# A change to a kernel

A Trainium2 kernel in Tile. Each change is traced through the code before it is run; then its result is given, and at the end why.

## The inputs

The reference program's inputs, by name, type and shape:

~~~text
x: float32 [32, 128, 128]
ctx_1024: float32 [32, 77, 128]
mask_Bx1xSxS2_ff1: float32 [32, 1, 128, 77]
L0_attn_Wq: float32 [128, 128]
L0_attn_Wk: float32 [128, 128]
L0_attn_Wv: float32 [128, 128]
L0_attn_Wo: float32 [128, 128]
L0_attn_gn_weight: float32 [128]
L0_attn_gn_bias: float32 [128]
L0_xattn_wq_w: float32 [128, 128]
L0_xattn_wq_b: float32 [128]
L0_xattn_wk_w: float32 [128, 128]
L0_xattn_wk_b: float32 [128]
L0_xattn_wv_w: float32 [128, 128]
L0_xattn_wv_b: float32 [128]
L0_xattn_wo_w: float32 [128, 128]
L0_xattn_wo_b: float32 [128]
L0_ffn_ln1_g: float32 [128]
L0_ffn_ln1_b: float32 [128]
L0_ffn_attn_w: float32 [128, 128]
L0_ffn_ln2_g: float32 [128]
L0_ffn_ln2_b: float32 [128]
L0_ffn_gate_w: float32 [8, 128]
L0_ffn_gate_proj: float32 [8, 512, 128]
L0_ffn_up_proj: float32 [8, 512, 128]
L0_ffn_down_proj: float32 [8, 128, 512]
L1_attn_W_write: float32 [128, 128]
L1_attn_W_read: float32 [128, 128]
L1_attn_decay: float32 []
L1_attn_log_alpha: float32 []
L1_xattn_Wq: float32 [128, 128]
L1_xattn_Wk: float32 [128, 128]
L1_xattn_Wv: float32 [128, 128]
L1_xattn_Wp: float32 [128, 128]
L1_xattn_bp: float32 [128]
L1_xattn_lq1: float32 [4]
L1_xattn_lk1: float32 [4]
L1_xattn_lq2: float32 [4]
L1_xattn_lk2: float32 [4]
L1_xattn_subln_w: float32 [8]
L1_ffn_Wg: float32 [8, 128]
L1_ffn_W1: float32 [8, 256, 128]
L1_ffn_W2: float32 [8, 128, 256]
L1_ffn_W3: float32 [8, 256, 128]
~~~

## The kernel

This version passes the check below. Parts that the changes do not touch are left out, as marked.

~~~python
import math
from contextlib import ExitStack
import numpy as np
import concourse.bass as bass
import concourse.tile as tile
from concourse import mybir
from concourse._compat import with_exitstack
F32 = mybir.dt.float32
I32 = mybir.dt.int32
U32 = mybir.dt.uint32
AF = mybir.ActivationFunctionType
ALU = mybir.AluOpType
AX = mybir.AxisListType
P = 128
B, S, D = 32, 128, 128
S2 = 77
G = 4
NG = B // G
NE = 8
CAP = B * S // NE
I0, I1 = 512, 256
NCH = 10
SPAD = NCH * P
STEPS = 16
DX = D + NE
HALF = 16
NT = 2 * HALF + NE - 1
WROW = 2 * I0 + (I0 // P) * D
EPS = 1e-5
NEG_INF = -1e9
LAMBDA_INIT = 0.8 - 0.6 * math.exp(-0.3 * 4)
WMATS = [
    "L0_attn_Wq", "L0_attn_Wk", "L0_attn_Wv", "L0_attn_Wo",
    "L0_xattn_wq_w", "L0_xattn_wk_w", "L0_xattn_wo_w", "L0_ffn_attn_w",
    "L1_attn_W_write", "L1_attn_W_read",
    "L1_xattn_Wq", "L1_xattn_Wk", "L1_xattn_Wp",
]
VECS = [
    "L0_attn_gn_weight", "L0_attn_gn_bias", "L0_xattn_wq_b", "L0_xattn_wk_b", "L0_xattn_wv_b",
    "L0_ffn_ln1_g", "L0_ffn_ln1_b", "L0_ffn_ln2_g", "L0_ffn_ln2_b",
    "subln", "decay", "log_alpha",
]
LAMS = ["L1_xattn_lq1", "L1_xattn_lk1", "L1_xattn_lq2", "L1_xattn_lk2"]
def first_head(c):
    return min(P * c // S2, 13)
def shape_constants():
    p = np.arange(P)
    cols = {}
    cols["ident"] = np.eye(P)
    cols["ones"] = np.ones((P, P))
    cols["before"] = (p[:, None] < p[None, :]) * 1.0
    cols["blk16"] = (p[:, None] // 16 == p[None, :] // 16) / 16.0
    cols["lag"] = np.maximum(p[None, :] - 1 - p[:, None], 0)
    cols["parity"] = np.broadcast_to(
        ((p[None, :] // 16) % 2 == np.arange(2)[:, None]).reshape(1, 2 * P), (P, 2 * P)
    )
    cols["qmask"] = (p[:, None] % 32) // 16 == np.arange(2)[None, :]
    cols["kmask0"] = ((p[:, None] % 32) // 8 == np.arange(4)[None, :]) / np.sqrt(8.0)
    cols["kmask1"] = ((p[:, None] % 32) // 4 == np.arange(8)[None, :]) * 0.5
    rows = p[:, None, None] + P * np.arange(NCH)[None, :, None]
    heads = np.array([first_head(c) for c in range(NCH)])[None, :, None] + np.arange(3)[None, None, :]
    cols["vmask"] = (rows // S2 == heads).reshape(P, NCH * 3)
    cols["iota8"] = np.broadcast_to(np.arange(NE)[None, :], (P, NE))
    cols["iota32"] = np.broadcast_to(np.arange(32)[None, :], (P, 32))
    cols["before16"] = (p[:, None] // 16 == p[None, :] // 16) & (p[:, None] < p[None, :])
    cols["lower16"] = (p[:, None] // 16 < p[None, :] // 16) / 16.0
    cols["tile_no"] = np.broadcast_to(np.arange(NT)[None, :], (P, NT))
    cols["quad"] = p[:, None] // 32 == np.arange(4)[None, :]
    cols["token"] = p[:, None] + P * (2 * np.arange(16)[None, None, :] + np.arange(2)[None, :, None]).reshape(1, B)
    cols["eps"] = np.full((P, 1), EPS)
    at, parts, n = {}, [], 0
    for name, v in cols.items():
        v = np.asarray(v, np.float32)
        at[name] = (n, n + v.shape[1])
        parts.append(v)
        n += v.shape[1]
    packed = np.ascontiguousarray(np.concatenate(parts, axis=1))
    gam = 1.0 - np.exp(np.linspace(math.log(1.0 / 32.0), math.log(1.0 / 512.0), 8)).astype(np.float32)
    lag = p[None, :] - p[:, None]
    dm = np.where(lag[:, None, :] >= 0, gam.astype(np.float64)[None, :, None] ** np.maximum(lag, 0)[:, None, :], 0.0)
    return packed, at, np.ascontiguousarray(dm.reshape(P, 8 * P).astype(np.float32))
def search_steps():
    steps = np.zeros((STEPS, 3), np.int64)
    for n in range(STEPS):
        sh = max(29 - 2 * n, 0)
        steps[n] = np.arange(1, 4) << sh
    return np.ascontiguousarray(np.broadcast_to(steps.reshape(1, -1), (P, 3 * STEPS)).astype(np.int32))
@with_exitstack
def kernel_body(ctx: ExitStack, tc: tile.TileContext, a: dict, at: dict):
    nc = tc.nc
    cp = ctx.enter_context(tc.tile_pool(name="const", bufs=1))
    st = ctx.enter_context(tc.tile_pool(name="stream", bufs=2))
    wk = ctx.enter_context(tc.tile_pool(name="work", bufs=2))
    sm = ctx.enter_context(tc.tile_pool(name="small", bufs=4))
    ps = ctx.enter_context(tc.tile_pool(name="ps", bufs=6, space=bass.MemoryType.PSUM))
    pa = ctx.enter_context(tc.tile_pool(name="pa", bufs=2, space=bass.MemoryType.PSUM))
    dr = ctx.enter_context(tc.tile_pool(name="dr", bufs=1, space=bass.MemoryType.DRAM))
    def bank(name):
        return ps.tile([P, 512], F32, tag="bank", name=name)
    def bank3(name):
        return bank(name).rearrange("p (b f) -> p b f", b=G)
    cst = cp.tile(list(a["consts"].shape), F32, name="cst")
    nc.sync.dma_start(cst, a["consts"])
    wm = cp.tile([P, len(WMATS), P], F32, name="wm")
    nc.sync.dma_start(wm, a["wmats"])
    vec = cp.tile([P, len(VECS)], F32, name="vec")
    nc.sync.dma_start(vec, a["vecs"])
    def c_(name):
        return cst[:, at[name][0] : at[name][1]]
    def w_(name):
        return wm[:, WMATS.index(name), :]
    def v_(name):
        i = VECS.index(name)
        return vec[:, i : i + 1]
    ident, ones = c_("ident"), c_("ones")
    dmat = cp.tile([P, 8, P], F32, name="dmat")
    wv = cp.tile([P, 16, 2, 8], F32, name="wv")
    rows = cp.tile([P, 2, P], F32, name="rows")
    lam_in = cp.tile([P, 4, 4], F32, name="lam_in")
    router = cp.tile([P, 2, NE], F32, name="router")
# ... lines 121 to 123 left out
    def load(g):
        xg = st.tile([P, G, D], F32, tag="xg", name=f"xg{g}")
        nc.sync.dma_start(xg, x_in[g])
        cT = st.tile([P, G, S2], F32, tag="cT", bufs=3, name=f"cT{g}")
        nc.sync.dma_start(cT, a["ctxT"][:, g * G : (g + 1) * G, :])
        mk = st.tile([P, G, S2], F32, tag="mk", name=f"mk{g}")
        nc.sync.dma_start(mk, a["mask"][g * G : (g + 1) * G].rearrange("b s k -> s b k"))
        loaded[g] = (xg, cT, mk)
# ... lines 132 to 139 left out
    xslot = [dr.tile([NT * P, D], F32, name=f"xslot{i}") for i in halves]
    yslot = [dr.tile([NT * P, D], F32, name=f"yslot{i}") for i in halves]
    accrow = dr.tile([NG, P, G, D], F32, name="accrow")
    vrow = dr.tile([NG, P, G, NCH * 27], F32, name="vrow")
    zero = cp.tile([P, G, D], F32, name="zero")
    nc.gpsimd.memset(zero, 0.0)
    cleared = []
    for i in halves:
        done = []
        for j in range(0, NT, G):
            n = min(G, NT - j)
            done.append(nc.sync.dma_start(xslot[i][j * P : (j + n) * P, :].rearrange("(j p) d -> p j d", p=P), zero[:, :n, :]))
        cleared.append(done)
    pick = [cp.tile([P, 2, NE, HALF], F32, name=f"pick{i}") for i in halves]
    share = [cp.tile([P, HALF, 2], F32, name=f"share{i}") for i in halves]
    place = [cp.tile([P, 2, HALF], I32, name=f"place{i}") for i in halves]
    which = [cp.tile([P, NT], I32, name=f"which{i}") for i in halves]
    score = cp.tile([P, 2, NE, B // 2], F32, name="score")
    xrow = dr.tile([B * S, DX], F32, name="xrow")
    total = dr.tile([B * S, D], F32, name="total")
    slots = dr.tile([NE * CAP], I32, name="slots")
    steps = cp.tile([P, STEPS, 3], I32, name="steps")
    nc.sync.dma_start(steps, a["steps"].rearrange("p (n k) -> p n k", k=3))
    gam = cp.tile([P, 1], F32, name="gam")
    nc.scalar.activation(gam, v_("decay"), AF.Sigmoid)
    lgam = cp.tile([P, 1], F32, name="lgam")
    nc.scalar.activation(lgam, gam, AF.Ln)
    mem = cp.tile([P, P], F32, name="mem")
    nc.scalar.activation(mem, c_("lag"), AF.Exp, scale=lgam)
    nc.vector.tensor_mul(mem, mem, c_("before"))
    alpha = cp.tile([P, 1], F32, name="alpha")
    nc.scalar.activation(alpha, v_("log_alpha"), AF.Exp)
    lprod = cp.tile([P, 2, 4], F32, name="lprod")
    lpair = lam_in.rearrange("p (m t) j -> p m t j", t=2)
    nc.vector.tensor_mul(lprod, lpair[:, :, 0, :], lpair[:, :, 1, :])
    lsum = cp.tile([P, 2], F32, name="lsum")
    nc.vector.tensor_reduce(lsum, lprod, AX.X, ALU.add)
    lexp = cp.tile([P, 2], F32, name="lexp")
    nc.scalar.activation(lexp, lsum, AF.Exp)
    lam = cp.tile([P, 1], F32, name="lam")
    nc.vector.tensor_scalar(lam, lexp[:, 0:1], lexp[:, 1:2], LAMBDA_INIT, ALU.subtract, ALU.add)
    subw = cp.tile([P, 1], F32, name="subw")
    nc.vector.tensor_scalar(subw, v_("subln"), 1.0 - LAMBDA_INIT, None, ALU.mult)
    def rsqrt(var, n, name):
        r = sm.tile([P, n], F32, tag=f"rs{n}", name=name)
        nc.scalar.activation(r, var, AF.Sqrt, bias=c_("eps"))
        nc.vector.reciprocal(r, r)
        return r
    def layernorm(out, x, name, apply="vector"):
        bs = sm.tile([P, G, 6], F32, tag="bst", name=f"bs_{name}")
        mv = sm.tile([P, G, 2], F32, tag="bmv", name=f"mv_{name}")
        for b in range(G):
            nc.vector.bn_stats(bs[:, b, :], x[:, b, :])
            nc.vector.bn_aggr(mv[:, b, :], bs[:, b, :])
        r = rsqrt(mv[:, :, 1], G, f"r_{name}")
        if apply == "scalar":
            nb = sm.tile([P, G], F32, tag="lnb", name=f"nb_{name}")
            nc.vector.scalar_tensor_tensor(nb, mv[:, :, 0], -1.0, r, ALU.mult, ALU.mult)
            for b in range(G):
                nc.scalar.activation(out[:, b, :], x[:, b, :], AF.Identity, bias=nb[:, b : b + 1], scale=r[:, b : b + 1])
            return
        for b in range(G):
            nc.vector.tensor_scalar(
                out[:, b, :], x[:, b, :], mv[:, b, 0:1], r[:, b : b + 1], ALU.subtract, ALU.mult
            )
    def transposed(x, name, scale=None, bias=None, out=None, width=D):
        pt = bank3(f"pt_{name}")
        for b in range(G):
            nc.tensor.transpose(pt[:, b, :], x[:, b, :width], ident)
        if out is None:
            out = wk.tile([P, G, S], F32, tag="xT", bufs=3, name=f"xT_{name}")
        if scale is None and bias is None:
            nc.scalar.copy(out, pt)
        else:
            nc.scalar.activation(
                out, pt, AF.Identity, bias=0.0 if bias is None else bias, scale=1.0 if scale is None else scale
            )
        return out
    def per_tile(xT, weight, name):
        po = bank3(f"po_{name}")
        for b in range(G):
            nc.tensor.matmul(po[:, b, :], lhsT=xT[:, b, :], rhs=weight, start=True, stop=True)
        return po
    def new_x(name, tag="xn", bufs=3):
        return st.tile([P, G, D], F32, tag=tag, bufs=bufs, name=name)
    def pre(name):
        return st.tile([P, G, D], F32, tag="pre", bufs=2, name=name)
    def retention(g):
# ... lines 228 to 232 left out
        qT = wk.tile([P, G, S], F32, tag="qT", name="rqT")
        nc.scalar.copy(qT, pq.rearrange("p (b s) -> p b s", b=G))
        pk = bank("pk")
        nc.tensor.matmul(pk, lhsT=w_("L0_attn_Wk"), rhs=xT, start=True, stop=True)
        kT = wk.tile([P, G, S], F32, tag="qT", name="rkT")
        nc.scalar.copy(kT, pk.rearrange("p (b s) -> p b s", b=G))
        pv = per_tile(xT3, w_("L0_attn_Wv"), "rv")
        par = c_("parity").rearrange("p (t f) -> p t f", t=2)
        py = pa.tile([P, G, S], F32, tag="acc", name="py")
        for b0 in range(0, G, 2):
            vz = wk.tile([P, 2, 2, D], F32, tag="vz", name="vz")
# ... lines 244 to 247 left out
            qm = wk.tile([P, 2, 2, S], F32, tag="qm", name="qm")
            nc.gpsimd.tensor_tensor(
                qm,
                qT[:, b0 : b0 + 2, :].unsqueeze(2).broadcast_to([P, 2, 2, S]),
                c_("qmask").unsqueeze(1).unsqueeze(3).broadcast_to([P, 2, 2, S]),
                ALU.mult,
            )
            rts = []
            for p in range(4):
# ... lines 257 to 262 left out
                rt = wk.tile([P, 2, 2, S], F32, tag="t2", bufs=6, name="rt")
# ... lines 264 to 278 left out
        bs = sm.tile([P, G, 6], F32, tag="bst", name="gn_bs")
        mv = sm.tile([P, G, 2], F32, tag="bmv", name="gn_mv")
# ... lines 281 to 284 left out
        nc.tensor.matmul(
            pm[:, : 2 * G], lhsT=c_("blk16"), rhs=mv.rearrange("p b t -> p (b t)"), start=True, stop=True
        )
        gm = sm.tile([P, G, 2], F32, tag="gm", name="gm")
        nc.vector.tensor_copy(gm, pm[:, : 2 * G].rearrange("p (b t) -> p b t", t=2))
        dv = sm.tile([P, G], F32, tag="dv", name="dv")
        nc.vector.tensor_sub(dv, mv[:, :, 0], gm[:, :, 0])
        nc.vector.tensor_mul(dv, dv, dv)
        pd2 = bank("gn_pd")
        nc.tensor.matmul(pd2[:, :G], lhsT=c_("blk16"), rhs=dv, start=True, stop=True)
        var = sm.tile([P, G], F32, tag="var", name="gvar")
        nc.vector.tensor_add(var, pd2[:, :G], gm[:, :, 1])
        r = rsqrt(var, G, "gn_r")
        sc = sm.tile([P, G], F32, tag="gsc", name="gsc")
        nc.vector.tensor_scalar(sc, r, v_("L0_attn_gn_weight"), None, ALU.mult)
        bi = sm.tile([P, G], F32, tag="gbi", name="gbi")
        nc.vector.tensor_mul(bi, gm[:, :, 0], sc)
        nc.vector.tensor_scalar(bi, bi, -1.0, v_("L0_attn_gn_bias"), ALU.mult, ALU.add)
        yn = wk.tile([P, G, S], F32, tag="xT", bufs=3, name="yn")
        for b in range(G):
            nc.scalar.activation(yn[:, b, :], py[:, b, :], AF.Identity, bias=bi[:, b : b + 1], scale=sc[:, b : b + 1])
        po = per_tile(yn, w_("L0_attn_Wo"), "ro")
        y = pre("ry")
# ... lines 308 to 311 left out
    def values(g, rep, b):
# ... lines 313 to 323 left out
        vc = st.tile([P, 2, NCH * 3, 9], F32, tag="vc", bufs=5, name="vc")
        nc.vector.tensor_mul(
            vc[:, :, :, 0:8].rearrange("p l r d -> p r l d"),
            pv[:, : 48 * NCH].rearrange("p (r l d) -> p r l d", l=2, d=8),
            c_("vmask").unsqueeze(2).unsqueeze(3).broadcast_to([P, NCH * 3, 2, 8]),
        )
        nc.gpsimd.tensor_copy(vc[:, :, :, 8], c_("vmask").unsqueeze(1).broadcast_to([P, 2, NCH * 3]))
        nc.sync.dma_start(vrow[g, :, b, :].rearrange("p (r d) -> p r d", d=9), vc[:, 1])
        return vc[:, 0]
    def attend(prob, vc, name):
        pT = wk.tile([P, NCH, S], F32, tag="pT", name=f"pT_{name}")
        for c0 in range(0, NCH, 4):
# ... lines 336 to 341 left out
            else:
                nc.scalar.copy(pT[:, c0 : c0 + n, :], pt[:, :n, :])
        po = pa.tile([P, 512], F32, tag="acc", name=f"pav_{name}")
        po = po[:, :144].rearrange("p (h d) -> p h d", d=9)
# ... lines 346 to 356 left out
    def new_prob(name):
        pr = wk.tile([P, SPAD], F32, tag="prob", name=name)
        nc.gpsimd.memset(pr[:, 16 * S2 :], 0.0)
        return pr, pr[:, : 16 * S2].rearrange("p (h k) -> p h k", k=S2)
    def cross0(g, x1, vcs):
# ... lines 362 to 365 left out
        qT = wk.tile([P, G, S], F32, tag="qT", name="cqT")
        nc.scalar.activation(
            qT, pq.rearrange("p (b s) -> p b s", b=G), AF.Identity, bias=v_("L0_xattn_wq_b")
        )
        pk = bank("cpk")[:, : G * S2]
        nc.tensor.matmul(pk, lhsT=w_("L0_xattn_wk_w"), rhs=cT.rearrange("p b k -> p (b k)"), start=True, stop=True)
        kT = wk.tile([P, G, S2], F32, tag="ckT", name="ckT")
        nc.scalar.activation(kT, pk.rearrange("p (b k) -> p b k", b=G), AF.Identity, bias=v_("L0_xattn_wk_b"))
        og = wk.tile([P, G, 16, 8], F32, tag="og", bufs=1, name="og0")
        def weights(b):
            km = wk.tile([P, 4, S2], F32, tag="km", name="km0")
            nc.gpsimd.tensor_tensor(
                km,
                kT[:, b, :].unsqueeze(1).broadcast_to([P, 4, S2]),
                c_("kmask0").unsqueeze(2).broadcast_to([P, 4, S2]),
                ALU.mult,
            )
            pr, ph = new_prob("prob0")
# ... lines 384 to 390 left out
            z = wk.tile([P, 16, S2], F32, tag="pT", name="z")
            nc.vector.tensor_scalar(z, ph, 0.0, NEG_INF, ALU.is_equal, ALU.mult)
            nc.gpsimd.tensor_tensor(ph, ph, z, ALU.add)
            mx = sm.tile([P, 16], F32, tag="mx", name="mx0")
            nc.vector.tensor_reduce(mx, ph, AX.X, ALU.max)
            nc.gpsimd.tensor_tensor(ph, ph, mx.unsqueeze(2).broadcast_to([P, 16, S2]), ALU.subtract)
            nc.scalar.activation(ph, ph, AF.Exp)
            return pr
        def reads(b, pr):
            po = attend(pr, vcs[b], "c0")
            rd = sm.tile([P, 16], F32, tag="rd", name="rd0")
            nc.vector.reciprocal(rd, po[:, :, 8])
            nc.vector.tensor_mul(og[:, b, :, :], po[:, :, 0:8], rd.unsqueeze(2).broadcast_to([P, 16, 8]))
        pr = weights(0)
# ... lines 405 to 409 left out
        yield
        oT = transposed(og.rearrange("p b h d -> p b (h d)"), "c0o", bias=v_("L0_xattn_wv_b"))
        po = per_tile(oT, w_("L0_xattn_wo_w"), "c0")
        xb = pre("c0xb")
        nc.gpsimd.tensor_tensor(xb, x1, rows[:, 0, :].unsqueeze(1).broadcast_to([P, G, D]), ALU.add)
        nc.vector.tensor_add(xb, po, xb)
        x2 = new_x(f"x2_{g}", tag="x2", bufs=2)
# ... lines 417 to 420 left out
    def route(g, x2):
        half, at0 = divmod(g * G, HALF)
        z = new_x("z1")
        layernorm(z, x2, "ln1")
        zT = transposed(z, "ln1", scale=v_("L0_ffn_ln1_g"), bias=v_("L0_ffn_ln1_b"))
        po = per_tile(zT, w_("L0_ffn_attn_w"), "fa")
        h = pre("fh")
        nc.vector.tensor_add(h, po, x2)
        z2 = st.tile([P, G, D], F32, tag="z2", bufs=HALF // G, name=f"z2_{g}")
        layernorm(z2, h, "ln2")
        z2s[g] = z2
        tT = transposed(z2, "ln2", scale=v_("L0_ffn_ln2_g"), bias=v_("L0_ffn_ln2_b"))
        nc.gpsimd.tensor_tensor(h, x2, h, ALU.add)
        nc.sync.dma_start(accrow[g], h)
        pl = bank("pl")[:, : G * NE].rearrange("p (b e) -> p b e", e=NE)
        for b in range(G):
            nc.tensor.matmul(pl[:, b, :], lhsT=tT[:, b, :], rhs=router[:, 0, :], start=True, stop=True)
        lg = sm.tile([P, G, NE], F32, tag="lg", name="lg")
        nc.vector.tensor_copy(lg, pl)
        tv = sm.tile([P, G, NE], F32, tag="tv", name="tv")
        ti = sm.tile([P, G, NE], U32, tag="ti", name="ti")
# ... lines 442 to 444 left out
        tf = sm.tile([P, G, 2], F32, tag="tf", name="tf")
# ... lines 446 to 449 left out
        dn = sm.tile([P, G], F32, tag="dn", name="dn")
        nc.vector.tensor_add(dn, ew[:, :, 0], ew[:, :, 1])
        nc.vector.reciprocal(dn, dn)
        nc.vector.tensor_mul(ew, ew, dn.unsqueeze(2).broadcast_to([P, G, 2]))
        for k in range(2):
            nc.vector.tensor_tensor(
                pick[half][:, k, :, at0 : at0 + G],
                c_("iota8").unsqueeze(2).broadcast_to([P, NE, G]),
                tf[:, :, k].unsqueeze(1).broadcast_to([P, NE, G]),
                ALU.is_equal,
            )
    def dispatch(half):
        sel = wk.tile([P, NE, HALF], F32, tag="sel", bufs=1, name="sel")
# ... lines 463 to 465 left out
        rank = wk.tile([P, P], F32, tag="rank", bufs=1, name="rank")
        nc.vector.tensor_tensor_scan(rank, ones, pt, 0.0, ALU.mult, ALU.add)
        tot = rank[:, P - 1 : P]
        po = bank("p_count")
        nc.tensor.matmul(po[:, 0:1], lhsT=c_("before16"), rhs=tot, start=True, stop=True)
        nc.tensor.matmul(po[:, 1:2], lhsT=c_("blk16"), rhs=tot, start=True, stop=True)
        full = sm.tile([P, 1], I32, tag="full", bufs=1, name="full")
        nc.vector.tensor_scalar(full, po[:, 1:2], 16.0, 127.0, ALU.mult, ALU.add)
        nc.vector.tensor_scalar(full, full, 7, None, ALU.arith_shift_right)
        tiles = sm.tile([P, 1], F32, tag="tiles", bufs=1, name="tiles")
        nc.vector.tensor_copy(tiles, full)
        nc.tensor.matmul(po[:, 2:3], lhsT=c_("lower16"), rhs=tiles, start=True, stop=True)
        first_tile = sm.tile([P, 1], F32, tag="ftile", bufs=1, name="ftile")
        nc.vector.tensor_copy(first_tile, po[:, 2:3])
        off = sm.tile([P, 1], F32, tag="off", bufs=1, name="off")
        nc.vector.tensor_scalar(off, first_tile, float(P), po[:, 0:1], ALU.mult, ALU.add)
        nc.vector.tensor_scalar(rank, rank, off, -1.0, ALU.add, ALU.add)
        pp = bank("pt_rank")[:, :P]
# ... lines 484 to 489 left out
        last_tile = sm.tile([P, 1], F32, tag="ltile", bufs=1, name="ltile")
        nc.vector.tensor_add(last_tile, first_tile, tiles)
        past = sm.tile([P, NT], F32, tag="past", bufs=1, name="past")
        nc.vector.tensor_scalar(past, c_("tile_no"), last_tile, P / 16.0, ALU.is_ge, ALU.mult)
        pw = bank("p_which")[:, :NT]
        nc.tensor.matmul(pw, lhsT=ones, rhs=past, start=True, stop=True)
        nc.vector.tensor_scalar(which[half], pw, float(P * (NE - 1)), c_("token")[:, 0:1], ALU.min, ALU.add)
        for b in range(HALF):
            for k in range(2):
                put = nc.gpsimd.indirect_dma_start(
                    out=xslot[half],
                    out_offset=bass.IndirectOffsetOnAxis(ap=place[half][:, k, b : b + 1].bitcast(U32), axis=0),
                    in_=z2s[(half * HALF + b) // G][:, b % G, :],
                    in_offset=None,
                )
                after(put, cleared[half])
                for other in sent[half]:
                    tc.declare_no_dep(put.ins, other.ins, reason="no two choices share a slot")
                sent[half].append(put)
            if b % 4 == 3:
                yield
    def sorted_experts(half):
        yield from dispatch(half)
        done = []
        for j0 in range(0, NT, G):
            n = min(G, NT - j0)
            xs = wk.tile([P, G, D], F32, tag="xs", bufs=2, name="xs0")
            get = nc.sync.dma_start(xs[:, :n, :], xslot[half][j0 * P : (j0 + n) * P, :].rearrange("(j p) d -> p j d", p=P))
            after(get, sent[half])
            pt = bank3("pt_xs")
            for j in range(n):
                nc.tensor.transpose(pt[:, j, :], xs[:, j, :], ident)
            xT = wk.tile([P, G, S], F32, tag="tT", bufs=2, name="tT0")
            nc.scalar.activation(
                xT[:, :n, :], pt[:, :n, :], AF.Identity, bias=v_("L0_ffn_ln2_b"), scale=v_("L0_ffn_ln2_g")
            )
            pd = pa.tile([P, G, D], F32, tag="acc", name="pd")
            for j in range(n):
                w = wk.tile([P, WROW], F32, tag="wt", bufs=3, name="wt")
                nc.gpsimd.indirect_dma_start(
                    out=w,
                    out_offset=None,
                    in_=table,
                    in_offset=bass.IndirectOffsetOnAxis(ap=which[half][:, j0 + j : j0 + j + 1].bitcast(U32), axis=0),
                )
                pg, pu = bank("pg"), bank("pu")
                for i, po in enumerate((pg, pu)):
                    for c in range(I0 // P):
                        cs = slice(c * P, (c + 1) * P)
                        nc.tensor.matmul(
                            po[:, cs], lhsT=w[:, i * I0 + c * P : i * I0 + (c + 1) * P], rhs=xT[:, j, :], start=True, stop=True
                        )
                sg = wk.tile([P, I0], F32, tag="t2", bufs=6, name="sg")
                nc.scalar.activation(sg, pg, AF.Silu)
                nc.vector.tensor_mul(sg, sg, pu)
                for c in range(I0 // P):
                    nc.tensor.matmul(
                        pd[:, j, :],
                        lhsT=sg[:, c * P : (c + 1) * P],
                        rhs=w[:, 2 * I0 + c * D : 2 * I0 + (c + 1) * D],
                        start=(c == 0),
                        stop=(c == I0 // P - 1),
                    )
                if j % 2:
                    yield
            y = wk.tile([P, G, D], F32, tag="ye", bufs=3, name="y0")
            nc.scalar.copy(y[:, :n, :], pd[:, :n, :])
            nc.sync.dma_start(yslot[half][j0 * P : (j0 + n) * P, :].rearrange("(j p) d -> p j d", p=P), y[:, :n, :])
    def combined(g):
        half, at0 = divmod(g * G, HALF)
        acc = st.tile([P, G, D], F32, tag="facc", bufs=2, name="facc")
        nc.sync.dma_start(acc, accrow[g])
        for b in range(G):
            both = wk.tile([P, 2, D], F32, tag="two", bufs=4, name="two")
            for k in range(2):
                nc.gpsimd.indirect_dma_start(
                    out=both[:, k, :],
                    out_offset=None,
                    in_=yslot[half],
                    in_offset=bass.IndirectOffsetOnAxis(ap=place[half][:, k, at0 + b : at0 + b + 1].bitcast(U32), axis=0),
                )
            for k in range(2):
                nc.vector.scalar_tensor_tensor(
                    acc[:, b, :], both[:, k, :], share[half][:, at0 + b, k : k + 1], acc[:, b, :], ALU.mult, ALU.add
                )
        x3 = new_x(f"x3_{g}", tag="x3", bufs=2)
        layernorm(x3, acc, "l0f")
        return x3
    def memory(g, x3):
        xT = wk.tile([P, G, S + 1], F32, tag="xTm", bufs=1, name="xTm")
        nc.gpsimd.memset(xT[:, :, 0:1], 0.0)
        transposed(x3, "mem", out=xT[:, :, 1:])
        pv = per_tile(xT[:, :, 1:], w_("L1_attn_W_write"), "mv")
        v = wk.tile([P, G, D], F32, tag="t2", bufs=6, name="mval")
        nc.scalar.copy(v, pv)
        pm = bank3("pm")
        for b in range(G):
            nc.tensor.matmul(pm[:, b, :], lhsT=xT[:, b, 0:S], rhs=xT[:, b, 1:], start=True, stop=True)
        am = wk.tile([P, G, S], F32, tag="t2", bufs=6, name="am")
        nc.vector.tensor_mul(am, pm, mem.unsqueeze(1).broadcast_to([P, G, S]))
        pr = bank3("pr")
        for b in range(G):
            nc.tensor.matmul(pr[:, b, :], lhsT=v[:, b, :], rhs=am[:, b, :], start=True, stop=True)
        rT = wk.tile([P, G, S], F32, tag="xT", bufs=3, name="rT")
        nc.scalar.copy(rT, pr)
        po = per_tile(rT, w_("L1_attn_W_read"), "mr")
        y = pre("my")
        nc.gpsimd.tensor_tensor(y, x3, x3, ALU.add)
        nc.vector.scalar_tensor_tensor(y, po, alpha, y, ALU.mult, ALU.add)
        x4 = new_x(f"x4_{g}")
        layernorm(x4, y, "l1a")
        return x4
    def cross1(g, x4, vcs, cT):
# ... lines 603 to 605 left out
        qT = wk.tile([P, G, S], F32, tag="qT", name="dqT")
        nc.scalar.copy(qT, pq.rearrange("p (b s) -> p b s", b=G))
        pk = bank("dpk")[:, : G * S2]
        nc.tensor.matmul(pk, lhsT=w_("L1_xattn_Wk"), rhs=cT.rearrange("p b k -> p (b k)"), start=True, stop=True)
        kT = wk.tile([P, G, S2], F32, tag="ckT", name="dkT")
        nc.scalar.copy(kT, pk.rearrange("p (b k) -> p b k", b=G))
        og = wk.tile([P, G, 16, 8], F32, tag="og", bufs=1, name="og1")
        kms = {}
        def weights(b, m):
            if m == 0:
                kms[b] = wk.tile([P, 8, S2], F32, tag="km", name="km1")
                nc.gpsimd.tensor_tensor(
                    kms[b],
                    kT[:, b, :].unsqueeze(1).broadcast_to([P, 8, S2]),
                    c_("kmask1").unsqueeze(2).broadcast_to([P, 8, S2]),
                    ALU.mult,
                )
            pr, ph = new_prob(f"prob{m + 1}")
            mx = sm.tile([P, 16], F32, tag="mx", name="mx1")
# ... lines 625 to 636 left out
        def reads(b, m, pr):
            po = attend(pr, vcs[:, b], f"c1{m}")
            rd = sm.tile([P, 16], F32, tag="rd", name="rd1")
            nc.vector.reciprocal(rd, po[:, :, 8])
            wide_rd = rd.unsqueeze(2).broadcast_to([P, 16, 8])
            if m == 0:
                nc.vector.tensor_mul(og[:, b, :, :], po[:, :, 0:8], wide_rd)
            else:
                nc.vector.tensor_scalar(rd, rd, lam, None, ALU.mult)
                a2 = wk.tile([P, 16, 8], F32, tag="a2", name="a2")
                nc.vector.tensor_mul(a2, po[:, :, 0:8], wide_rd)
                nc.gpsimd.tensor_tensor(og[:, b, :, :], og[:, b, :, :], a2, ALU.subtract)
        steps = [(b, m) for b in range(G) for m in range(2)]
        pr = weights(*steps[0])
# ... lines 651 to 657 left out
        sq = wk.tile([P, G * 16, 8], F32, tag="t2", bufs=6, name="sq")
        ogf = og.rearrange("p b h d -> p (b h) d")
        nc.scalar.activation(sq, ogf, AF.Square)
        ms = sm.tile([P, G * 16], F32, tag="ms", name="ms")
        nc.vector.tensor_reduce(ms, sq, AX.X, ALU.add)
        nc.vector.tensor_scalar(ms, ms, 1.0 / 8.0, None, ALU.mult)
        r = rsqrt(ms, G * 16, "rms")
        nc.gpsimd.tensor_tensor(ogf, ogf, r.unsqueeze(2).broadcast_to([P, G * 16, 8]), ALU.mult)
        oT = transposed(og.rearrange("p b h d -> p b (h d)"), "c1o", scale=subw)
        po = per_tile(oT, w_("L1_xattn_Wp"), "c1")
        xb = pre("c1xb")
        nc.gpsimd.tensor_tensor(xb, x4, rows[:, 1, :].unsqueeze(1).broadcast_to([P, G, D]), ALU.add)
        nc.vector.tensor_add(xb, po, xb)
        both = st.tile([P, G, DX], F32, tag="x5", bufs=2, name="x5")
# ... lines 672 to 686 left out
    def small(shape, dtype, name, bufs=1):
        return tk.tile(shape, dtype, tag=name, bufs=bufs, name=name)
    def summed(lhsT, x, n, name):
        pt = bank(f"tot_{name}")[:, :n]
        nc.tensor.matmul(pt, lhsT=lhsT, rhs=x, start=True, stop=True)
        return pt
    def choose():
# ... lines 694 to 696 left out
        sT = wk.tile([P, 2 * P], F32, tag="qT", name="sT")
        nc.vector.tensor_copy(sT, pt[:, 0:2, :].rearrange("p j s -> p (j s)"))
        enough = CAP / 16 - 1 / 32
        def count(out, op, scalar, total):
            nc.vector.tensor_scalar(out, sT, scalar, None, op, ALU.add, accum_out=total)
        hit = wk.tile([P, 2 * P], F32, tag="qm", name="hit")
        c0 = small([P, 1], F32, "c0")
        count(hit, ALU.is_ge, 0.0, c0)
        tot = summed(c_("blk16"), c0, 1, "sign")
        key = small([P, 1], I32, "key")
        nc.vector.tensor_scalar(key, tot, enough, -1.0, ALU.is_lt, ALU.mult)
        cand = small([P, 3], I32, "cand", 2)
        nc.vector.tensor_tensor(cand, steps[:, 0, :], key.broadcast_to([P, 3]), ALU.bitwise_xor)
        for n in range(STEPS):
            sh, k = max(29 - 2 * n, 0), 3 if n < STEPS - 1 else 1
            cnt = small([P, 3], F32, "cnt", 2)
            for i in range(k):
                count(hit, ALU.is_ge, cand[:, i : i + 1].bitcast(F32), cnt[:, i : i + 1])
            tot = summed(c_("blk16"), cnt[:, :k], k, "bits")
            gain = small([P, 3], F32, "gain", 2)
            nc.vector.tensor_scalar(gain[:, :k], tot, enough, float(1 << sh), ALU.is_ge, ALU.mult)
            up = small([P, 1], I32, "up", 2)
            with nc.allow_low_precision(reason="sums of a few powers of two"):
# ... lines 720 to 727 left out
        above = wk.tile([P, 2 * P], F32, tag="qT", name="above")
        same = wk.tile([P, 2 * P], F32, tag="qm", name="same")
        cc = small([P, 2], F32, "cc")
        count(above, ALU.is_gt, least, cc[:, 0:1])
        count(same, ALU.is_equal, least, cc[:, 1:2])
        need = small([P, 1], F32, "need")
        nc.vector.tensor_scalar(need, summed(c_("blk16"), cc[:, 0:1], 1, "above"), -16.0, float(CAP), ALU.mult, ALU.add)
        off = small([P, 2], F32, "off")
        nc.vector.tensor_copy(off, summed(c_("before16"), cc, 2, "off"))
        ra = wk.tile([P, 2 * P], F32, tag="vz", name="ra")
        rs = wk.tile([P, 2 * P], F32, tag="vz", name="rs")
        one = wk.tile([P, 2 * P], F32, tag="t2", bufs=6, name="one")
        nc.gpsimd.memset(one, 1.0)
        nc.vector.tensor_tensor_scan(ra, one, above, 0.0, ALU.mult, ALU.add)
        nc.vector.tensor_tensor_scan(rs, one, same, 0.0, ALU.mult, ALU.add)
        keep = small([P, 2 * P], F32, "keep")
        nc.vector.tensor_scalar(keep, rs, off[:, 1:2], need, ALU.add, ALU.is_le)
# ... lines 745 to 753 left out
    def strength(taken):
# ... lines 755 to 761 left out
        dg = small([NE, NE], F32, "dg")
        nc.vector.tensor_scalar(dg, ident[:NE, :NE], t8, -1.0, ALU.mult, ALU.mult)
        pb = bank("pb2")[:, :NE]
        nc.tensor.matmul(pb, lhsT=ones[:NE, :], rhs=dg, start=True, stop=True)
# ... lines 766 to 769 left out
        for j in range(2):
            nc.gpsimd.tensor_tensor(w[:, j], score[:, j], wide, ALU.add)
        nc.scalar.activation(w, w, AF.Exp)
        nc.gpsimd.tensor_tensor(w, w, taken, ALU.mult)
        part = small([P, NE], F32, "part", 2)
        nc.vector.tensor_reduce(part, w.rearrange("p j e i -> p e j i"), AX.XY, ALU.add)
        inv = small([P, NE], F32, "inv")
        nc.vector.reciprocal(inv, summed(ones, part, NE, "sum"))
        return ntop, inv
    def gathered(place):
        H = B // 2
# ... lines 781 to 787 left out
        nc.vector.tensor_scalar(lo, pi, 15, None, ALU.bitwise_and)
        token = c_("token").rearrange("p (j i) -> p j i", j=2)
        index = []
        for q in range(2):
            es = slice(4 * q, 4 * q + 4)
            po = bank("pslot")[:, :64]
            for j in range(2):
                ol = wk.tile([P, H, 4, 16], F32, tag="pT", bufs=2, name="ol")
                nc.vector.tensor_tensor(
                    ol.rearrange("p i e x -> p e i x"),
                    lo[:, j, es, :].unsqueeze(3).broadcast_to([P, 4, H, 16]),
                    c_("iota32")[:, :16].unsqueeze(1).unsqueeze(1).broadcast_to([P, 4, H, 16]),
                    ALU.is_equal,
                )
                flat = ol.rearrange("p i e x -> p i (e x)")
                nc.gpsimd.tensor_tensor(flat, flat, token[:, j, :].unsqueeze(2).broadcast_to([P, H, 64]), ALU.mult)
                for k in range(2):
                    ks = slice(k * H // 2, (k + 1) * H // 2)
                    oh = wk.tile([P, H // 2, 4, 32], F32, tag="prob", bufs=2, name="oh")
                    nc.vector.tensor_tensor(
                        oh.rearrange("p i e x -> p e i x"),
                        hi[:, j, es, ks].unsqueeze(3).broadcast_to([P, 4, H // 2, 32]),
                        c_("iota32").unsqueeze(1).unsqueeze(1).broadcast_to([P, 4, H // 2, 32]),
                        ALU.is_equal,
                    )
# ... lines 813 to 821 left out
            nc.vector.tensor_tensor(
                own, po.rearrange("p (e x) -> p e x", e=4), c_("quad").unsqueeze(2).broadcast_to([P, 4, 16]), ALU.mult
            )
            ids = small([P, 16], I32, "ids", 2)
            with nc.allow_low_precision(reason="one term is a whole number and the others are zero"):
                nc.vector.tensor_reduce(ids, own.rearrange("p e x -> p x e"), AX.X, ALU.add)
            part = slots[4 * q * CAP : 4 * (q + 1) * CAP]
            nc.sync.dma_start(part.rearrange("(p x) -> p x", x=16), ids)
            ix = small([P, 4, 4], I32, "ix", 2)
            nc.sync.dma_start(ix, part.rearrange("(e p t) -> p e t", e=4, t=4))
            index.append(ix)
        return index, taken
    def moe1(index, taken):
        nh = I1 // P
        wts = []
        for e in range(0, NE, 2):
            w = wk.tile([P, 2, 2 * I1 + nh * D], F32, tag="wt", bufs=3, name="wt1")
            nc.sync.dma_start(w, a["experts1"][e : e + 2].rearrange("e p w -> p e w"))
            wts += [w[:, 0], w[:, 1]]
        rows_of = []
        for e in range(NE):
            xs = st.tile([P, 4, DX], F32, tag="vc", bufs=5, name="xs")
            rows_of.append(xs)
        def fetch(e):
            for t in range(4):
                nc.gpsimd.indirect_dma_start(
                    out=rows_of[e][:, t, :],
                    out_offset=None,
                    in_=xrow,
                    in_offset=bass.IndirectOffsetOnAxis(ap=index[e // 4][:, e % 4, t : t + 1].bitcast(U32), axis=0),
                )
        for e in range(NE):
            fetch(e)
        ntop, inv = strength(taken)
        before = []
        for e in range(NE):
            xs = rows_of[e]
            tT = wk.tile([P, G, S], F32, tag="xT", bufs=3, name="tT1")
            transposed(xs, "x5b", out=tT, width=D)
            gate = small([P, 4], F32, "gate", 2)
            nc.scalar.activation(gate, xs[:, :, D + e], AF.Exp, bias=ntop[:, e : e + 1])
            nc.vector.tensor_scalar(gate, gate, inv[:, e : e + 1], None, ALU.mult)
            hts = []
            for c in range(I1 // P):
                pg = bank("pg")
                nc.tensor.matmul(pg, lhsT=wts[e][:, c * P : (c + 1) * P], rhs=tT.rearrange("p b s -> p (b s)"), start=True, stop=True)
                pu = bank("pu")
                nc.tensor.matmul(pu, lhsT=wts[e][:, I1 + c * P : I1 + (c + 1) * P], rhs=tT.rearrange("p b s -> p (b s)"), start=True, stop=True)
                sg = wk.tile([P, G * S], F32, tag="t2", bufs=6, name="sg1")
                nc.scalar.activation(sg, pg, AF.Silu)
                nc.vector.tensor_mul(sg, sg, pu)
                hts.append(sg)
            pd = pa.tile([P, G, D], F32, tag="acc", name="pd1")
            for t in range(4):
                for c in range(I1 // P):
                    nc.tensor.matmul(
                        pd[:, t, :], lhsT=hts[c][:, t * S : (t + 1) * S], rhs=wts[e][:, 2 * I1 + c * D : 2 * I1 + (c + 1) * D],
                        start=(c == 0), stop=(c == I1 // P - 1),
                    )
            ye = wk.tile([P, G, D], F32, tag="ye", bufs=3, name="ye")
            nc.vector.tensor_tensor(ye, pd, gate.unsqueeze(2).broadcast_to([P, 4, D]), ALU.mult)
            now = []
            for t in range(4):
                add = nc.gpsimd.indirect_dma_start(
                    out=total,
                    out_offset=bass.IndirectOffsetOnAxis(ap=index[e // 4][:, e % 4, t : t + 1].bitcast(U32), axis=0),
                    in_=ye[:, t, :],
                    in_offset=None,
                    compute_op=ALU.add,
                )
                after(add, before)
                for other in now:
                    tc.declare_no_dep(add.ins, other.ins, reason="rows of one expert differ")
                now.append(add)
            before = now
        for g in range(NG):
            yg = pre("ysum")
            get = nc.sync.dma_start(yg, total[g * G * S : (g + 1) * G * S, :].rearrange("(b s) d -> s b d", s=S))
            after(get, before)
            y = new_x(f"out_{g}")
            layernorm(y, yg, "l1f", apply="scalar")
            nc.sync.dma_start(x_out[g], y)
    def after(inst, others):
        for other in others:
            tc.add_manual_dep(
                inst.ins, other.ins.name, mybir.DependencyInfo(mybir.DependencyClass.Sync, mybir.DependencyReason.DATA)
            )
    def load_context(g):
        cT = st.tile([P, G, S2], F32, tag="cT", bufs=3, name=f"cTb{g}")
        nc.sync.dma_start(cT, a["ctxT"][:, g * G : (g + 1) * G, :])
        vc = st.tile([P, G, NCH * 3, 9], F32, tag="vc1", bufs=2, name="vc1")
        nc.sync.dma_start(vc, vrow[g].rearrange("p b (r d) -> p b r d", d=9))
        return vc, cT
    def first(g):
        if g + 1 < NG:
            load(g + 1)
        cT = loaded[g][1]
        x1 = retention(g)
        yield
        rep = wk.tile([P, G, 3, S2], F32, tag="rep", bufs=1, name="rep")
        nc.gpsimd.tensor_copy(rep, cT.unsqueeze(2).broadcast_to([P, G, 3, S2]))
        x2 = yield from cross0(g, x1, [values(g, rep, b) for b in range(G)])
        yield
        route(g, x2)
    context = {}
    def last(g):
        x3 = combined(g)
        yield
        x4 = memory(g, x3)
        yield
        vc, cT = context.pop(g)
        if g + 1 < NG:
            context[g + 1] = load_context(g + 1)
        yield from cross1(g, x4, vc, cT)
    def chain(stage, groups):
        for g in groups:
            yield from stage(g)
            yield
    def weave(*streams):
        streams = list(streams)
        while streams:
            for s in list(streams):
                if next(s, streams) is streams:
                    streams.remove(s)
# ... lines 946 to 951 left out
    tk = ctx.enter_context(tc.tile_pool(name="topk", bufs=1))
    index, taken = gathered(choose())
    moe1(index, taken)
def laid_out(i):
# ... lines 956 to 961 left out
    named = dict(i, subln=np.tile(i["L1_xattn_subln_w"], 16))
# ... lines 963 to 968 left out
    d["router"] = np.stack([i["L0_ffn_gate_w"].T, i["L1_ffn_Wg"].T], axis=1)
    for layer, (gate, up, down) in enumerate(
        (("L0_ffn_gate_proj", "L0_ffn_up_proj", "L0_ffn_down_proj"), ("L1_ffn_W1", "L1_ffn_W3", "L1_ffn_W2"))
    ):
        w = i[down]
        w = np.transpose(w.reshape(NE, D, w.shape[2] // P, P), (0, 3, 2, 1)).reshape(NE, P, -1)
        d[f"experts{layer}"] = np.concatenate([np.transpose(i[gate], (0, 2, 1)), np.transpose(i[up], (0, 2, 1)), w], axis=2)
    d["consts"], d["dmat"], d["steps"] = packed, dmat, search_steps()
    return {k: np.ascontiguousarray(v) for k, v in d.items()}, at
def kernel(**inputs):
# ... lines 979 to 983 left out
    for name, v in data.items():
        arrays[f"in_{name}"] = v
        aps[name] = nc.dram_tensor(f"in_{name}", v.shape, mybir.dt.from_np(v.dtype), kind="ExternalInput").ap()
    aps["out"] = nc.dram_tensor("out_0", (B * S, D), F32, kind="ExternalOutput").ap()
# ... lines 988 to 992 left out
~~~

## The check

Each version is built for the chip and then run in the instruction-level simulator with its race detector on. The run must end, and the outputs must be finite and agree with the reference within bounds. A version can fail by a data race, a semaphore race, a deadlock, NaN or inf, wrong values, a read of memory that it has not written, or a refusal by the build. The simulator fills memory that was never written with NaN and refuses most reads of bytes that still belong to an earlier tile. Tile gives a tile its slot at its first write; tiles of one tag take their slots in the order in which the code first writes them, while other ready work may be reordered; a deadlock over slots is found when the kernel is built. The race detector takes semaphore waits and drains, with what follows from them, as order. Queue order serves between TensorE's matmuls and transposes, except in the row-tile case below; on another engine it does not order a compute instruction's write after an earlier compute instruction's read, whatever the distance. It also counts as data races, when nothing orders them, two engines on one PSUM bank and 32-partition quadrant, reads included; two matmuls from different row tiles of one tiling mode into one bank and quadrant; and two Pool instructions in which different Q7 cores both read or both write the same 16 partitions, the cores being counted from each operand's start partition. A wait on an engine's compute instruction covers its earlier compute instructions. Most reads of SBUF or PSUM bytes last written under another tensor's name are refused, padding included.

## Change 1, to the kernel above

~~~diff
--- before.py
+++ after.py
@@ -182,8 +182,7 @@
     nc.vector.tensor_scalar(subw, v_("subln"), 1.0 - LAMBDA_INIT, None, ALU.mult)
     def rsqrt(var, n, name):
         r = sm.tile([P, n], F32, tag=f"rs{n}", name=name)
-        nc.scalar.activation(r, var, AF.Sqrt, bias=c_("eps"))
-        nc.vector.reciprocal(r, r)
+        nc.gpsimd.tensor_scalar(r, var, EPS, -0.5, ALU.add, ALU.pow)
         return r
     def layernorm(out, x, name, apply="vector"):
         bs = sm.tile([P, G, 6], F32, tag="bst", name=f"bs_{name}")
@@ -540,7 +539,8 @@
                             po[:, cs], lhsT=w[:, i * I0 + c * P : i * I0 + (c + 1) * P], rhs=xT[:, j, :], start=True, stop=True
                         )
                 sg = wk.tile([P, I0], F32, tag="t2", bufs=6, name="sg")
-                nc.scalar.activation(sg, pg, AF.Silu)
+                nc.scalar.activation(sg, pg, AF.Tanh, scale=0.5)
+                nc.vector.scalar_tensor_tensor(sg, sg, 1.0, pg, ALU.add, ALU.mult)
                 nc.vector.tensor_mul(sg, sg, pu)
                 for c in range(I0 // P):
                     nc.tensor.matmul(
@@ -553,7 +553,7 @@
                 if j % 2:
                     yield
             y = wk.tile([P, G, D], F32, tag="ye", bufs=3, name="y0")
-            nc.scalar.copy(y[:, :n, :], pd[:, :n, :])
+            nc.scalar.mul(y[:, :n, :], pd[:, :n, :], 0.5)
             nc.sync.dma_start(yslot[half][j0 * P : (j0 + n) * P, :].rearrange("(j p) d -> p j d", p=P), y[:, :n, :])
     def combined(g):
         half, at0 = divmod(g * G, HALF)
@@ -860,7 +860,7 @@
             transposed(xs, "x5b", out=tT, width=D)
             gate = small([P, 4], F32, "gate", 2)
             nc.scalar.activation(gate, xs[:, :, D + e], AF.Exp, bias=ntop[:, e : e + 1])
-            nc.vector.tensor_scalar(gate, gate, inv[:, e : e + 1], None, ALU.mult)
+            nc.vector.tensor_scalar(gate, gate, inv[:, e : e + 1], 0.5, ALU.mult, ALU.mult)
             hts = []
             for c in range(I1 // P):
                 pg = bank("pg")
@@ -868,7 +868,8 @@
                 pu = bank("pu")
                 nc.tensor.matmul(pu, lhsT=wts[e][:, I1 + c * P : I1 + (c + 1) * P], rhs=tT.rearrange("p b s -> p (b s)"), start=True, stop=True)
                 sg = wk.tile([P, G * S], F32, tag="t2", bufs=6, name="sg1")
-                nc.scalar.activation(sg, pg, AF.Silu)
+                nc.scalar.activation(sg, pg, AF.Tanh, scale=0.5)
+                nc.vector.scalar_tensor_tensor(sg, sg, 1.0, pg, ALU.add, ALU.mult)
                 nc.vector.tensor_mul(sg, sg, pu)
                 hts.append(sg)
             pd = pa.tile([P, G, D], F32, tag="acc", name="pd1")
~~~

### Trace

**Step 1. The diff, hunk by hunk.**
- Hunk 1, `rsqrt`: a ScalarE `Sqrt` with bias `c_("eps")` and a VectorE `reciprocal` become one Pool instruction, `nc.gpsimd.tensor_scalar(r, var, EPS, -0.5, ALU.add, ALU.pow)`. Tags `rs4` and `rs64`, pool `small`, four slots each.
- Hunk 2, `sorted_experts`: `AF.Silu` becomes `AF.Tanh` with scale 0.5, plus a VectorE `scalar_tensor_tensor` reading `sg` (tag `t2`) and bank `pg`.
- Hunk 3, `y`: `nc.scalar.copy` becomes `nc.scalar.mul(..., 0.5)` from `pd` (tag `acc`) to `y` (tag `ye`).
- Hunk 4, `moe1`, `gate`: the second operation changes from none to a multiply by 0.5.
- Hunk 5, `moe1`, `sg1`: the same Tanh form as hunk 2.

**Step 2. `rsqrt`: are the operands legal for Pool?** The Trainium skill's PSUM page states that GpSimd cannot touch PSUM, so each caller's `var` matters.
- `layernorm` passes `mv[:, :, 1]`, from `sm.tile([P, G, 2], ...)`: SBUF, four elements at a step of two.
- `retention` passes `var`, tag `var`, also from `sm`. The add that reads `pd2[:, :G]` in PSUM stays on VectorE.
- `cross1` passes `ms`, `[P, 64]` from `sm`.

The output `r` is in `sm` as well, so no Pool operand lies in PSUM. Shapes are `[P, 4]` to `[P, 4]` and `[P, 64]` to `[P, 64]`. Both scalars are fp32 immediates. Whether Pool accepts `ALU.pow` in `tensor_scalar` is not stated: the Trainium skill does not say. Nothing printed shows it refused, and Pool's cores run software for each opcode. This stays a residual risk for H.

**Step 3. `rsqrt`: value.** The old result was 1 / sqrt(var + 1e-5), since `cols["eps"]` is filled with `EPS`. The new one is (var + 1e-5) to the power -0.5, the same function. The base must be positive. `bn_aggr` yields a variance, `ms` is a sum of squares over 8, and `gvar` adds a squared deviation `dv * dv`, averaged by `blk16`, to the averaged variance. Every base is at least about 1e-5, so the result is at most about 316, and no NaN or inf arises.

**Step 4. `rsqrt`: order around the new Pool instruction.** Its neighbours change. In `layernorm`, VectorE `bn_aggr` writes `mv`, Pool reads it, then VectorE reads `r` in `tensor_scalar`, or in `scalar_tensor_tensor` for `apply="scalar"`, whose ScalarE activations read it as well. Each pair shares a named tile, so Tile adds the semaphores.

In `cross1`, the next consumer is Pool itself: `nc.gpsimd.tensor_tensor(ogf, ogf, r.unsqueeze(2)...)`. Could different Q7 cores meet on the same partitions? Every operand starts at partition 0 and spans 128, so core k writes and reads partitions 16k to 16k+15 in both instructions. The read-after-write on `r` is a tracked tile dependency besides. The removed `reciprocal` rewrote `r` in place; nothing else relied on that write.

**Step 5. `rsqrt`: slots.** For `rs4`, calls 1 to 4 take four slots and call 5 waits for the readers of call 1's tile. Those readers follow immediately in the code and do not need call 5. Code order of first writes is unchanged; only the writing engine moves. Can the Pool queue, now also holding `rsqrt`, form a cycle with the indirect DMAs? In `combined`, the gathers into `both` precede `layernorm(x3, acc, "l0f")`, and `acc` needs all of them: b=0, k=0 up to b=3, k=1. With four slots on `two`, each is released by the VectorE accumulates, which do not need `r`. In `dispatch`, the scatters read `z2s`, finished earlier by `route`. No edge points back from an earlier Pool item to a later `rsqrt`.

**Step 6. Hunk 2: algebra.** Silu(x) is x·sigmoid(x) = 0.5·x·(1 + tanh(x/2)). `AF.Tanh, scale=0.5` gives tanh(x/2). `scalar_tensor_tensor(sg, sg, 1.0, pg, ALU.add, ALU.mult)` gives (tanh + 1)·x, twice Silu. The `tensor_mul` by `pu` gives twice the hidden value, and the down matmul is linear, so `pd` is doubled. Cancellation at large negative x leaves an absolute error near 1e-7 times x, which is small.

**Step 7. Hunk 2: PSUM operands and banks.** The PSUM page allows a VectorE instruction at most one PSUM tensor input. The new instruction has `sg` in SBUF and `pg` in PSUM; the next has `sg` and `pu`. One each. Does ScalarE read `pg` while VectorE reads the same bank, which that page counts as a collision? VectorE needs `sg` from the Tanh, a tracked dependency, so the first read of the bank is complete. Writing `sg` in place is elementwise over the same 512 columns.

**Step 8. Hunk 2: bank lifetime.** `pg` is now held until the VectorE instruction. With six banks, j=0 takes `pg`, `pu`; j=1 takes two more; j=2 may use two more. The release of `pu` already needed Tanh's `sg` and then VectorE; `pg` is now released one VectorE instruction earlier than `pu`. Neither needs a later bank, so no slot cycle is added. `sg` on `t2` keeps six slots and one tile per trip.

**Step 9. Hunk 3.** `nc.scalar.mul(y[:, :n, :], pd[:, :n, :], 0.5)` restores the factor before `yslot` is stored. NT is 39: trips use n=4, and the last, j0=36, uses n=3. Only `:n` is written and stored, so no unwritten column moves. `combined` reads `yslot` with unchanged `share`.

**Step 10. Hunks 4 and 5.** `gate` is multiplied by `inv` and then by 0.5. A pointer scalar with an immediate is a form used in `rank, rank, off, -1.0`. `ye` is `pd * gate`, so expert 0, a middle expert and expert 7 each get the factor exactly once. `sg1` is `[P, 512]` and `pg` is `[P, 512]`. The two `hts` tiles per expert still fit six `t2` slots. Bank reads are ordered as in step 7. `gate` has no other printed consumer.

**Step 11. Selection.** The `rsqrt` rounding moves scores slightly, and `choose` picks by threshold (partly left out). The differences are of rounding size, and a flip at a boundary is possible but not indicated.

**Step 12. Forecast.** The riskiest new access is VectorE's read of `pg` after ScalarE's; the dependency through `sg` closes it. The two factors of 2 are each undone once. What remains is whether Pool takes `pow`, and a rounding flip in selection. A pass is expected.

Verdict before the run: it passes the check (chance of passing: 84 in 100).

### Result

The version was refused by the build.

~~~text
AssertionError: tensor_scalar on nc.gpsimd: op0=add and op1=pow must each be one of bypass, add, subtract, mult, max, min, is_equal, is_gt, is_ge, is_le, is_lt, the Pool engine's TENSOR_SCALAR op set (neuron-cc: NCC_IXCG966 "Instruction engine check failed (Pool)"; a bit-vector op pair is a Vector-engine-only form there, NCC_IBIR766). not_equal and the bit-vector ops run on nc.vector.tensor_scalar; divide, pow, mod and abs_max on neither engine's tensor_scalar
  line 939, in chain: yield from stage(g)
  line 920, in first: x1 = retention(g)
  line 296, in retention: r = rsqrt(var, G, "gn_r")
  line 185, in rsqrt: nc.gpsimd.tensor_scalar(r, var, EPS, -0.5, ALU.add, ALU.pow)
~~~

## Trying a fix

The build refuses `nc.gpsimd.tensor_scalar(r, var, EPS, -0.5, ALU.add, ALU.pow)` at line 185, reached from `retention` at line 296, its first `rsqrt` call to be built. Of the pair, `add` is in Pool's listed set and `pow` is not. Step 2 left that question open. The message puts `pow` on neither engine's `tensor_scalar`, so moving the instruction to VectorE would not help. Hunk 1 set this off, and every other caller shares the helper. A repair has to supply 1 / sqrt(var + EPS) by supported instructions. The earlier `Sqrt` activation with bias `c_("eps")`, then `reciprocal`, does so; mending the helper covers `layernorm` and `cross1` too. No other printed line uses `pow`, and the Tanh hunks stay.

~~~diff
--- before.py
+++ after.py
@@ -183,5 +183,6 @@
     def rsqrt(var, n, name):
         r = sm.tile([P, n], F32, tag=f"rs{n}", name=name)
-        nc.gpsimd.tensor_scalar(r, var, EPS, -0.5, ALU.add, ALU.pow)
+        nc.scalar.activation(r, var, AF.Sqrt, bias=c_("eps"))
+        nc.vector.reciprocal(r, r)
         return r
     def layernorm(out, x, name, apply="vector"):
~~~

The two lines are those of the passing kernel, so the refused pair is gone and `rs4` and `rs64` keep their counts and sizes. What remains is Tanh in place of Silu: one PSUM input per VectorE instruction, the bank's reads ordered through `sg`, and each factor of 2 undone once. The refusal came before the expert code was built, so a fault there could still show; a rounding flip in `choose` is the other small risk. A pass is likely. Chance of passing: 91 in 100.

The patched version passed the check.

The run confirms that the build accepts the restored `rsqrt` and that the Tanh form, with its factors of 0.5, passes the check; it was not run on a chip. The patch cures the fault. It gives up all of hunk 1: the root is on ScalarE and the reciprocal on VectorE again, not on Pool. No other printed line needs mending, and no run tested hunks 2 to 5 one by one.

## Why change 1 failed

The deciding rule comes from the build's message: both operations of a Pool `tensor_scalar` must belong to that engine's set for this instruction, whatever the memory or shape of the operands. Before the change no printed line asked for a power: `rsqrt` took the root by an activation function, `AF.Sqrt`, and inverted it by `nc.vector.reciprocal`, so neither half depended on that set.

On a chip. The build refuses this version, so no program exists and nothing reaches a chip.

The trace in hindsight. Step 2 went wrong. It asked the right question, whether Pool accepts `ALU.pow` in `tensor_scalar`, and then left it with "Nothing printed shows it refused, and Pool's cores run software for each opcode." Software dispatch by opcode does not show that every operation within an opcode is accepted. Step 12 then forecast a pass on that open point.

The printed code gave a warning rather than the list itself. Its Pool arithmetic visible in print goes through `tensor_tensor` with add, subtract and mult, and no printed line of the kernel before the change uses `ALU.pow` or a Pool `tensor_scalar`. A new engine, operation and instruction form came together in one line with no precedent.

Step 2 also says that the inputs `mv`, `var` and `ms` lie in SBUF, which holds. The Tanh form that steps 6 to 10 trace stands unchanged in the patched version.

To carry over. When a change moves arithmetic to Pool `tensor_scalar`, check both operations against that engine's set for that instruction: `add` is in it, while `pow` is refused there and, by the message, on VectorE's `tensor_scalar` too. An operation with no printed precedent in that instruction form on that engine is an open point that should lower the forecast, though it decides nothing alone.
